# A change to a kernel

A Trainium2 kernel in Tile. Each change is traced through the code before it is run; then its result is given, and at the end why.

## The inputs

From the reference program:

~~~python
kernel_name = 'mk_recurrent_d1_jaxref_r4_6749d9'
~~~

The reference program's inputs, by name, type and shape:

~~~text
L0_attn_x: float32 [8, 512, 512]
L0_attn_Wq: float32 [512, 512]
L0_attn_bq: float32 [512]
L0_attn_Wk: float32 [512, 512]
L0_attn_bk: float32 [512]
L0_attn_Wv: float32 [512, 512]
L0_attn_bv: float32 [512]
L0_attn_Wo: float32 [512, 512]
L0_attn_bo: float32 [512]
L0_ffn_SU_ug: float32 [512]
L0_ffn_SU_dp: float32 [2048]
L0_ffn_Wscale_ug: float32 [4096]
L0_ffn_Wscale_dp: float32 [512]
L0_ffn_W_up: float32 [2048, 512]
L0_ffn_W_gate: float32 [2048, 512]
L0_ffn_W_down: float32 [512, 2048]
~~~

## The kernel

This version passes the check below. Lines that stand in the diff are not repeated here, as marked.

~~~python
from contextlib import ExitStack, contextmanager
import concourse.bass as bass
import concourse.tile as tile
from concourse import mybir
from concourse.masks import make_identity
from concourse._compat import with_exitstack
F32 = mybir.dt.float32
AF = mybir.ActivationFunctionType
ALU = mybir.AluOpType
PSUM = bass.MemoryType.PSUM
DRAM = bass.MemoryType.DRAM
P1, P2, P7, P3, P4, P5, P6 = range(7)
@with_exitstack
def kernel_body(
    ctx: ExitStack,
    tc: tile.TileContext,
    x: bass.AP,
    wq_t: bass.AP,
    wk_t: bass.AP,
    wv_t: bass.AP,
    wo_t: bass.AP,
    wup_t: bass.AP,
    wgate_t: bass.AP,
    wdown_t: bass.AP,
    cols: bass.AP,
    bo: bass.AP,
    wscale_dp: bass.AP,
    out: bass.AP,
):
    nc = tc.nc
    P = 128
    B, L, D = x.shape
    FF = wup_t.shape[1]
    KD = D // P
# ... lines 35 to 49 stand in the diff
    dram = ctx.enter_context(tc.tile_pool(name="dram", bufs=1, space=DRAM))
    @contextmanager
    def background(behind=150):
        at = tc.cur_priority
        tc.cur_priority = at + behind
        yield
        tc.cur_priority = at
    cols_sb = const.tile([P, cols.shape[1]], F32, tag="cols", name="cols_sb")
    offs = {}
    at = 0
    for name, n in (
        ("bq", KD), ("bk", KD), ("bv", KD), ("su_ug", KD),
        ("su_dp", NF), ("w_up", NF), ("w_gate", NF),
    ):
        offs[name] = at
        at += n
    def col(name, i, n=1):
        return cols_sb[:, offs[name] + i : offs[name] + i + n]
    bo_c = const.tile([P, KD], F32, tag="bo_c", name="bo_c")
    wsc_c = const.tile([P, KD], F32, tag="wsc_c", name="wsc_c")
    ident = const.tile([P, P], F32, tag="ident", name="ident")
    had = const.tile([P, P], F32, tag="had", name="had")
    ones = const.tile([P, 1], F32, tag="ones", name="ones")
    su_ug = const.tile([P, KD], F32, tag="su_ug", name="su_ug")
    su_dp = const.tile([P, NF], F32, tag="su_dp", name="su_dp")
    def load_x(b, t=None, parts=1):
        if t is None:
            t = xin.tile([P, NT, D], F32, tag="x", name=f"x_{b}")
        n = NT // parts
        for i in range(0, NT, n):
            nc.sync.dma_start(
                t[:, i : i + n], x[b, i * P : (i + n) * P, :].rearrange("(n p) d -> p n d", p=P)
            )
        return t
    def layernorm(b, xt, parts=1):
        n = NT // parts
        for i in range(0, NT, n):
            mv = small.tile([P, n, 2], F32, tag="mv", name=f"mv_{b}_{i}")
            for t in range(n):
                st = small.tile([P, 6], F32, tag="st", name=f"st_{b}_{i}_{t}")
                nc.vector.bn_stats(st, xt[:, i + t, :])
                nc.vector.bn_aggr(mv[:, t, :], st)
            rstd = small.tile([P, n], F32, tag="rstd", name=f"rstd_{b}_{i}")
            nc.vector.tensor_scalar(rstd, mv[:, :, 1], EPS, None, ALU.add)
            nc.scalar.activation(rstd, rstd, AF.Sqrt)
            nc.vector.reciprocal(rstd, rstd)
            for t in range(n):
                nc.vector.tensor_scalar(
                    xt[:, i + t, :], xt[:, i + t, :], mv[:, t, 0:1], rstd[:, t : t + 1],
                    ALU.subtract, ALU.mult,
                )
    def transposed(b, xt, xo):
        s = b % 2
        for t in range(NT):
# ... lines 104 to 123 stand in the diff
        eng.tensor_tensor(o[..., P4, :], o[..., P2, :], o[..., P6, :], ALU.subtract)
        eng.tensor_tensor(o[..., P7, :], o[..., P3, :], o[..., P7, :], ALU.subtract)
    def encode_weights(eng, w):
        eng.tensor_tensor(w[:, :, P5, :], w[:, :, P7, :], w[:, :, P4, :], ALU.add)
        eng.tensor_tensor(w[:, :, P6, :], w[:, :, P5, :], w[:, :, P1, :], ALU.subtract)
        eng.tensor_tensor(w[:, :, P3, :], w[:, :, P2, :], w[:, :, P6, :], ALU.subtract)
        eng.tensor_tensor(w[:, :, P7, :], w[:, :, P1, :], w[:, :, P7, :], ALU.subtract)
    kept = {}
    def new_w(name):
        return wpool.tile([P, 2, 7, P], F32, tag="w", name=f"w_{name}")
    def keep_w(name, w):
        d = dram.tile([P, 2 * 7 * P], F32, tag=f"d_{name}", name=f"d_{name}")
        nc.sync.dma_start(d, w.rearrange("p j s e -> p (j s e)"))
        kept[name] = d
        return w
    def stream_w(name):
# ... lines 140 to 176 stand in the diff
                nc.scalar.copy(s, p)
            else:
# ... lines 179 to 339 stand in the diff
        s = src.rearrange("p (a t h) e -> p a t (h e)", t=2, h=h)
        d = dst.rearrange("p (a t h) e -> p a t (h e)", t=2, h=h)
# ... lines 342 to 349 stand in the diff
                r[:, :, a * P : (a + 1) * P], src[:, c0 : c0 + P].rearrange("(c p) e -> p c e", p=P)
            )
        butterfly(nc.vector, r2, r, 2)
        butterfly(nc.vector, r, r2, 1)
        w = new_w(f"{name}_{f}")
        for b in range(2):
            p = ps.tile([P, 2, 2, P], F32, tag="t", name=f"pw_{name}_{f}_{b}")
            tc.keep_in_program_order(
                nc.tensor.matmul(
                    p.rearrange("p j a e -> p (j a e)"), had,
                    r[:, 2 * b : 2 * b + 2].rearrange("p c e -> p (c e)"), start=True, stop=True,
                )
            )
            for j in range(2):
                place = (slice(P1, P7 + 1, 2), slice(P2, P4 + 1, 3))[b]
                nc.scalar.activation(
                    w[:, j, place, :], p[:, j], AF.Copy, scale=su_ug[:, 2 * b + j : 2 * b + j + 1]
                )
# ... lines 368 to 376 stand in the diff
        butterfly(nc.vector, r2, r, 2)
        butterfly(nc.vector, r, r2, 1)
        return r
    def fold_down(o, r):
        for a in range(NF // 4):
            p = ps.tile([P, 4, P], F32, tag="t", name=f"pwd_{o}_{a}")
            tc.keep_in_program_order(
                nc.tensor.matmul(
                    p.rearrange("p c e -> p (c e)"), had,
                    r[:, 4 * a : 4 * a + 4].rearrange("p c e -> p (c e)"), start=True, stop=True,
                )
            )
            for c in range(4):
                nc.scalar.activation(
                    r[:, 4 * a + c], p[:, c], AF.Copy, scale=su_dp[:, 4 * a + c : 4 * a + c + 1]
                )
        nc.sync.dma_start(wd_f[:, o * P : (o + 1) * P].rearrange("(c p) e -> p c e", p=P), r)
    sources = {"q": wq_t, "k": wk_t, "v": wv_t, "o": wo_t}
    def first_w(m, g):
        if m == "gate":
            return folded_w(m, wgate_t, g)
# ... lines 398 to 417 stand in the diff
            p, m, g = queue.pop(0)
            ahead.append(((m, g), (first_w if p == 0 else later_w)(m, g)))
    def get_w(m, g):
        ask(3 if m == "down" or len(queue) < later else 2)
        key, w = ahead.pop(0)
# ... lines 423 to 429 stand in the diff
    nc.scalar.dma_start(wsc_c, wscale_dp.rearrange("(c p) -> p c", p=P))
    make_identity(nc, ident)
    had2 = const.tile([P, P], F32, tag="had2", name="had2")
    src = ident
    for i in range(7):
        dst = had if i % 2 == 0 else had2
        s = src.rearrange("p (a t h) -> p a t h", t=2, h=1 << i)
        d = dst.rearrange("p (a t h) -> p a t h", t=2, h=1 << i)
# ... lines 438 to 444 stand in the diff
    nc.vector.memset(ones, 1.0)
# ... lines 446 to 485 stand in the diff
    import concourse.bacc as bacc
    from concourse.bass_utils import run_bass_kernel_spmd
    a = {k[3:]: np.asarray(v) for k, v in inputs.items()}
    def columns(v):
        return v.reshape(-1, 128).T
    laid = {
        "x": a["attn_x"],
        "wq_t": a["attn_Wq"].T,
        "wk_t": a["attn_Wk"].T,
        "wv_t": a["attn_Wv"].T,
        "wo_t": a["attn_Wo"].T,
        "wup_t": a["ffn_W_up"].T,
        "wgate_t": a["ffn_W_gate"].T,
        "wdown_t": a["ffn_W_down"].T,
        "cols": np.concatenate(
            [
                columns(a[n])
                for n in (
                    "attn_bq", "attn_bk", "attn_bv", "ffn_SU_ug", "ffn_SU_dp", "ffn_Wscale_ug",
                )
            ],
            axis=1,
        ),
        "bo": a["attn_bo"],
        "wscale_dp": a["ffn_Wscale_dp"],
    }
    nc = bacc.Bacc("TRN2", target_bir_lowering=False, num_devices=1)
    arrays, args = {}, []
    for name, v in laid.items():
        v = np.ascontiguousarray(v)
        arrays[f"in_{name}_dram"] = v
        args.append(
            nc.dram_tensor(f"in_{name}_dram", v.shape, mybir.dt.from_np(v.dtype), kind="ExternalInput").ap()
        )
    args.append(nc.dram_tensor("out_0_dram", _OUT, F32, kind="ExternalOutput").ap())
    with tile.TileContext(nc) as tc:
        kernel_body(tc, *args)
    r = run_bass_kernel_spmd(nc, [arrays], core_ids=[0])
    return r.results[0]["out_0_dram"]
~~~

## The check

Each version is built for the chip and then run in the instruction-level simulator with its race detector on. The run must end, and the outputs must be finite and agree with the reference within bounds. A version can fail by a data race, a semaphore race, a deadlock, NaN or inf, wrong values, a read of memory that it has not written, or a refusal by the build. The simulator fills memory that was never written with NaN and refuses most reads of bytes that still belong to an earlier tile. Tile gives a tile its slot at its first write; tiles of one tag take their slots in the order in which the code first writes them, while other ready work may be reordered; a deadlock over slots is found when the kernel is built.

## Change 1, to the kernel above

~~~diff
--- before.py
+++ after.py
@@ -35,15 +35,16 @@
     NT = L // P
     NF = FF // P
     NG = NF // 2
+    NU = NG // 2
+    H = L // 2
     EPS = 1e-5
     QSCALE = 32 ** -0.5
     const = ctx.enter_context(tc.tile_pool(name="const", bufs=1))
     xop = ctx.enter_context(tc.tile_pool(name="xop", bufs=1))
-    hop = ctx.enter_context(tc.tile_pool(name="hop", bufs=4))
+    hop = ctx.enter_context(tc.tile_pool(name="hop", bufs=2))
     wpool = ctx.enter_context(tc.tile_pool(name="wpool", bufs=4))
     xin = ctx.enter_context(tc.tile_pool(name="xin", bufs=1))
-    keep = ctx.enter_context(tc.tile_pool(name="keep", bufs=1))
-    t4 = ctx.enter_context(tc.tile_pool(name="t4", bufs=8))
+    t8 = ctx.enter_context(tc.tile_pool(name="t8", bufs=6))
     snap = ctx.enter_context(tc.tile_pool(name="snap", bufs=6))
     small = ctx.enter_context(tc.tile_pool(name="small", bufs=2))
     ps = ctx.enter_context(tc.tile_pool(name="ps", bufs=2, space=PSUM))
@@ -104,20 +105,26 @@
             pt = ps.tile([P, KD, P], F32, tag="t", name=f"pt_{b}_{t}")
             for c in range(KD):
                 nc.tensor.transpose(pt[:, c, :], xt[:, t, c * P : (c + 1) * P], ident)
-            o = xo[:, :, :, t * P : (t + 1) * P]
+            q = 2 * (t // 2)
+            o = xo[:, :, q : q + 2, t % 2 * P : t % 2 * P + P]
             if s == 0:
-                nc.scalar.copy(
-                    o[:, :, P1 : P2 + 1].rearrange("p j h t -> p h j t"),
-                    pt.rearrange("p (h j) t -> p h j t", h=2),
-                )
+                nc.scalar.copy(o[:, P1 : P2 + 1], pt.rearrange("p (h j) t -> p h j t", h=2))
             else:
                 b12, b22 = pt[:, 0:2], pt[:, 2:4]
-                nc.scalar.copy(o[:, :, P3], b22)
-                nc.vector.tensor_tensor(o[:, :, P5], b12, o[:, :, P1], ALU.subtract)
-                nc.vector.tensor_tensor(o[:, :, P6], b22, o[:, :, P5], ALU.subtract)
-                nc.vector.tensor_tensor(o[:, :, P7], o[:, :, P3], b12, ALU.subtract)
+                nc.scalar.copy(o[:, P3], b22)
+                nc.vector.tensor_tensor(o[:, P5], b12, o[:, P1], ALU.subtract)
+                nc.vector.tensor_tensor(o[:, P6], b22, o[:, P5], ALU.subtract)
+                nc.vector.tensor_tensor(o[:, P7], o[:, P3], b12, ALU.subtract)
         if s == 1:
-            nc.vector.tensor_tensor(xo[:, :, P4], xo[:, :, P2], xo[:, :, P6], ALU.subtract)
+            o = xo[:, :, 0:4]
+            nc.vector.tensor_tensor(o[:, P4], o[:, P2], o[:, P6], ALU.subtract)
+    def inner_tokens(xo):
+        nc.vector.tensor_tensor(xo[:, :, P5], xo[:, :, P7], xo[:, :, P1], ALU.subtract)
+        nc.vector.tensor_tensor(xo[:, :, P6], xo[:, :, P3], xo[:, :, P5], ALU.subtract)
+        nc.vector.tensor_tensor(xo[:, :, P4], xo[:, :, P2], xo[:, :, P6], ALU.subtract)
+    def inner_t3(xo, factors):
+        for i in factors:
+            nc.vector.tensor_tensor(xo[:, i, P7], xo[:, i, P3], xo[:, i, P7], ALU.subtract)
     def encode_tokens(eng, o):
         eng.tensor_tensor(o[..., P5, :], o[..., P7, :], o[..., P1, :], ALU.subtract)
         eng.tensor_tensor(o[..., P6, :], o[..., P3, :], o[..., P5, :], ALU.subtract)
@@ -140,37 +147,54 @@
         w = new_w(name)
         nc.sync.dma_start(w.rearrange("p j s e -> p (j s e)"), kept[name])
         return w
-    def raw_w(name, src, r0, dr, c0, dc, eng):
+    def raw_w(name, src, n0, dn, step, c0, dc, eng):
         w = new_w(name)
         for a in range(2):
+            tiles = src[:, c0 + a * dc : c0 + a * dc + P].rearrange("(n p) e -> p n e", p=P)
             for b in range(2):
+                n = n0 + b * dn
                 place = (P1, P2, P7, P4)[2 * a + b]
-                nc.sync.dma_start(
-                    w[:, :, place, :],
-                    src[r0 + b * dr : r0 + b * dr + 2 * P, c0 + a * dc : c0 + a * dc + P].rearrange(
-                        "(j p) e -> p j e", p=P
-                    ),
-                )
+                nc.sync.dma_start(w[:, :, place, :], tiles[:, n : n + step + 1 : step])
         encode_weights(eng, w)
         return keep_w(name, w)
-    tail = []
-    def step():
-        if tail:
-            tail.pop(0)()
-    def flush():
-        while tail:
-            step()
-    def group(name, ws, os, dst, then, bias=(None, None), late=False, at_x=None, add=False, done=None):
+    def inner_w(u, i):
+        w = xin.tile([P, 2, 7, P], F32, tag="x", name=f"w2_{u}_{i}")
+        for lane, m in enumerate(("gate", "up")):
+            for a in range(2):
+                d = kept[f"{m}_{u + a * NU}"][:, :].rearrange("p (j s e) -> p j s e", j=2, s=7)
+                place = (slice(P1, P2 + 1), slice(P7, P4 + 1, 2))[a]
+                nc.sync.dma_start(w[:, lane, place, :], d[:, :, i, :])
+        encode_weights(nc.vector, w)
+        keep_w(f"gu_{u}_{i}", w)
+    agenda = []
+    now = [0, 0]
+    def at(place, fn):
+        agenda.append((now[0] + place, now[1], fn))
+        now[1] += 1
+    def advance(n):
+        now[0] += n
+        while agenda and min(agenda)[0] < now[0]:
+            step = min(agenda, key=lambda e: e[:2])
+            agenda.remove(step)
+            step[2]()
+    def drain():
+        advance(max([0] + [e[0] + 1 - now[0] for e in agenda]))
+    def bank(tag, name, n):
+        return ps.tile([P, n, L // n], F32, tag=tag, bufs={"px": 3, "py": 1, "pz": 2}[tag], name=f"{tag}_{name}")
+    def group(name, ws, rhs, dst, then, bias=(None, None), early=None, at_x=None, add=False, done=None):
         n = len(ws)
+        u = n
         def product(p, i, first, ks=None):
             for k in ks or range(n):
+                r = rhs(k, i)
                 nc.tensor.matmul(
-                    p, ws[k][:, i, :], os[k][:, i, :],
+                    p.rearrange("p a t -> p (a t)") if len(r.shape) == 2 else p, ws[k][:, i, :], r,
                     start=(first and k == 0), stop=(k == n - 1), skip_group_check=True,
                 )
-        def snapshot(p, what, i):
+        def snapshot(what, i):
             s = snap.tile([P, L], F32, tag="s", name=f"{what}_{name}")
             b = bias[min(i, 1)]
+            p = px.rearrange("p a t -> p (a t)")
             if add:
                 nc.vector.tensor_tensor(s, p, dst[i], ALU.add)
             elif b is None:
@@ -179,161 +203,279 @@
                 nc.scalar.activation(s, p, AF.Identity, bias=b)
             return s
         def output(i, s, p):
-            nc.vector.tensor_tensor(dst[i], s, p, ALU.add)
+            nc.vector.tensor_tensor(dst[i], s, p.rearrange("p a t -> p (a t)"), ALU.add)
             if done:
                 done(i)
-        px = ps.tile([P, L], F32, tag="px", name=f"px_{name}")
-        py = ps.tile([P, L], F32, tag="py", name=f"py_{name}")
-        pz = ps.tile([P, L], F32, tag="pz", name=f"pz_{name}")
-        if late:
-            product(px, P1, True, range(n - 1))
-            step()
-            product(py, P2, True, range(n - 1))
-            flush()
-            product(px, P1, True, range(n - 1, n))
-            product(py, P2, True, range(n - 1, n))
-        else:
-            product(px, P1, True)
+        px, py, pz = (bank(t, name, 2) for t in ("px", "py", "pz"))
+        sums = {}
+        def p1(ks=None):
+            product(px, P1, True, ks)
+            if ks is None or n - 1 in ks:
+                sums["a"] = snapshot("sa", 0)
+        def p2():
             product(py, P2, True)
-            step()
-        sa = snapshot(px, "sa", 0)
-        output(0, sa, py)
-        product(px, P6, False)
-        flush()
-        sb = snapshot(px, "sb", 1)
-        product(pz, P7, True)
-        product(px, P5, False)
-        sc = snapshot(px, "sc", 2)
-        output(2, sc, pz)
-        def last_x():
+            output(0, sums["a"], py)
+        def p6():
+            product(px, P6, False)
+            sums["b"] = snapshot("sb", 1)
+        def p7(ks=None):
+            product(pz, P7, True, ks)
+        def p5():
+            product(px, P5, False)
+            sums["c"] = snapshot("sc", 2)
+            output(2, sums["c"], pz)
+        def p3():
             product(px, P3, False)
             if at_x:
-                at_x(px)
-        def last_z():
+                at_x(px.rearrange("p a t -> p (a t)"))
+        def p4():
             product(pz, P4, False)
-            output(1, sb, pz)
+            output(1, sums["b"], pz)
             if then:
-                then(px)
-        tail.extend((last_x, last_z))
+                then(px.rearrange("p a t -> p (a t)"))
+        if early:
+            a, b = range(early), range(early, n)
+            at(0, lambda: p1(a))
+            at(u, lambda: p7(a))
+            late = max([u] + [e[0] - now[0] for e in agenda])
+            at(late, lambda: p1(b))
+            at(late, lambda: p7(b))
+            at(late, p6)
+            at(late + u, p2)
+            at(late + 2 * u, p5)
+        else:
+            at(0, p1)
+            at(u, p2)
+            at(3 * u, p6)
+            at(5 * u, p7)
+            at(6 * u, p5)
+        at(9 * u, p3)
+        at(11 * u, p4)
+        advance(7 * u)
+    def block_product(name, w, x, out, add, done):
+        px, py, pz = (bank(t, name, 2) for t in ("px", "py", "pz"))
+        sums = {}
+        def product(p, i, first):
+            for lane in range(2):
+                nc.tensor.matmul(
+                    p[:, lane], w[:, lane, i, :], x[:, i, :],
+                    start=(first and lane == 0), stop=True, skip_group_check=True,
+                )
+        def read(what, m, q):
+            s = snap.tile([P, 2, H], F32, tag="s", name=f"{what}_{name}")
+            if add is None:
+                nc.scalar.copy(s, px)
+            else:
+                nc.vector.tensor_tensor(s, px, add[:, m, :, q], ALU.add)
+            return s
+        def p1():
+            product(px, P1, True)
+            sums["a"] = read("sa", 0, 0)
+        def p2():
+            product(py, P2, True)
+            nc.vector.tensor_tensor(out[:, 0, :, 0], sums["a"], py, ALU.add)
+        def p7():
+            product(pz, P7, True)
+        def p6():
+            product(px, P6, False)
+            sums["b"] = read("sb", 1, 0)
+        def p5():
+            product(px, P5, False)
+            sums["c"] = read("sc", 1, 1)
+            nc.vector.tensor_tensor(out[:, 1, :, 1], sums["c"], pz, ALU.add)
+        def p3():
+            product(px, P3, False)
+            if add is None:
+                nc.scalar.copy(out[:, 0, :, 1], px)
+            else:
+                nc.vector.tensor_tensor(out[:, 0, :, 1], px, add[:, 0, :, 1], ALU.add)
+        def p4():
+            product(pz, P4, False)
+            nc.vector.tensor_tensor(out[:, 1, :, 0], sums["b"], pz, ALU.add)
+            if done:
+                done()
+        for place, fn in ((0, p1), (2, p2), (3, p7), (4, p6), (8, p5), (12, p3), (13, p4)):
+            at(place, fn)
+        advance(7)
+    def x_rhs(xo):
+        return lambda k, i: xo[:, i, k : k + 3 : 2, :]
     def attention(p, xo, get_w, between):
-        xs = [xo[:, 0], xo[:, 1]]
-        cos = []
+        co = hop.tile([P, 2, 7, L], F32, tag="h", name=f"co_{p}")
         n = iter(range(6))
         def project(m, g, then):
             w = get_w(m, g)
-            lo = t4.tile([P, 2, L], F32, tag="t", name=f"{m}lo_{p}_{g}")
-            hi = t4.tile([P, 2, L], F32, tag="t", name=f"{m}hi_{p}_{g}")
+            r = t8.tile([P, 2, 2, L], F32, tag="t", name=f"{m}_{p}_{g}")
             b = (col("b" + m, g), col("b" + m, g + 2))
             def whole(px):
-                nc.scalar.activation(lo[:, 1], px, AF.Identity, bias=b[0])
-                then((lo, hi))
-            group(f"{m}_{p}_{g}", [w[:, 0], w[:, 1]], xs, (lo[:, 0], hi[:, 0], hi[:, 1]), whole, b)
+                nc.scalar.activation(r[:, 0, 1], px, AF.Identity, bias=b[0])
+                then(r)
+            group(
+                f"{m}_{p}_{g}", [w[:, 0], w[:, 1]], x_rhs(xo),
+                (r[:, 0, 0], r[:, 1, 0], r[:, 1, 1]), whole, b,
+            )
             between(next(n))
-        def elu_plus_one(t, name):
-            neg = t4.tile([P, 2, L], F32, tag="t", name=f"neg_{name}")
-            nc.vector.tensor_scalar(neg, t, 0.0, None, ALU.min)
-            nc.scalar.activation(neg, neg, AF.Exp)
-            nc.vector.scalar_tensor_tensor(t, t, 0.0, neg, ALU.max, ALU.add)
+        def elu_plus_one(r, name):
+            neg = t8.tile([P, 2, 2, L], F32, tag="t", name=f"neg_{name}")
+            for h in range(2):
+                nc.vector.tensor_scalar(neg[:, h], r[:, h], 0.0, None, ALU.min)
+                nc.scalar.activation(neg[:, h], neg[:, h], AF.Exp)
+                nc.vector.scalar_tensor_tensor(r[:, h], r[:, h], 0.0, neg[:, h], ALU.max, ALU.add)
         def heads(g):
-            co = hop.tile([P, 7, L], F32, tag="h", name=f"co_{p}_{g}")
-            cos.append(co)
             phi = {}
-            def with_k(ks):
-                phi["k"] = ks
+            def with_k(k):
+                phi["k"] = k
+                elu_plus_one(k, f"k_{p}_{g}")
+            def with_v(v):
+                k = phi["k"]
                 for h in range(2):
-                    elu_plus_one(ks[h], f"k_{p}_{g}_{h}")
-            def with_v(vs):
-                ks = phi["k"]
-                for h in range(2):
-                    nc.gpsimd.tensor_tensor(vs[h], vs[h], ks[h], ALU.mult)
+                    nc.gpsimd.tensor_tensor(v[:, h], v[:, h], k[:, h], ALU.mult)
                     for s in range(2):
                         nc.vector.tensor_tensor_scan(
-                            ks[h][:, s], ones.to_broadcast([P, L]), vs[h][:, s], 0.0, ALU.mult, ALU.add
+                            k[:, h, s], ones.to_broadcast([P, L]), v[:, h, s], 0.0, ALU.mult, ALU.add
                         )
-            def with_q(qs):
-                ks = phi["k"]
+            def with_q(q):
+                k = phi["k"]
+                elu_plus_one(q, f"q_{p}_{g}")
                 for h in range(2):
-                    elu_plus_one(qs[h], f"q_{p}_{g}_{h}")
                     nc.vector.scalar_tensor_tensor(
-                        co[:, h : h + 3 : 2, :], ks[h], QSCALE, qs[h], ALU.mult, ALU.mult
+                        co[:, g, h : h + 3 : 2, :], k[:, h], QSCALE, q[:, h], ALU.mult, ALU.mult
                     )
-                encode_tokens(nc.gpsimd, co)
+                encode_tokens(nc.gpsimd, co[:, g])
             project("k", g, with_k)
             project("v", g, with_v)
             project("q", g, with_q)
         for g in range(2):
             heads(g)
-        return cos
-    def project_out(p, co, get_w, s_sb):
+        return co
+    def put_by(name, t):
+        d = dram.tile([P, 4 * L], F32, tag=f"d_{name}", name=f"d_{name}")
+        nc.sync.dma_start(d, t.rearrange("p o s t -> p (o s t)"))
+        kept[name] = d
+    def fetch(name):
+        t = t8.tile([P, 2, 2, L], F32, tag="t", name=name)
+        nc.sync.dma_start(t.rearrange("p o s t -> p (o s t)"), kept[name])
+        return t
+    def project_out(p, co, get_w):
         def out_tiles(g):
             w = get_w("o", g)
             b = (bo_c[:, g : g + 1], bo_c[:, g + 2 : g + 3])
+            r = t8.tile([P, 2, 2, L], F32, tag="t", name=f"o_{p}_{g}")
+            def whole(px):
+                nc.scalar.activation(r[:, 0, 1], px, AF.Identity, bias=b[0])
+                put_by(f"s_{p}_{g}", r)
             group(
-                f"o_{p}_{g}", [w[:, 0], w[:, 1]], co,
-                (s_sb[:, g, 0], s_sb[:, g + 2, 0], s_sb[:, g + 2, 1]),
-                lambda px: nc.scalar.activation(s_sb[:, g, 1], px, AF.Identity, bias=b[0]), b,
+                f"o_{p}_{g}", [w[:, 0], w[:, 1]], lambda k, i: co[:, k, i, :],
+                (r[:, 0, 0], r[:, 1, 0], r[:, 1, 1]), whole, b,
             )
         for g in range(2):
             out_tiles(g)
-    def hidden(p, f, xo, get_w):
-        xs = [xo[:, 0], xo[:, 1]]
+    def hidden(p, f, xo, ho, get_w):
         w = get_w("gate", f)
-        lo = t4.tile([P, 2, L], F32, tag="t", name=f"glo_{p}_{f}")
-        hi = t4.tile([P, 2, L], F32, tag="t", name=f"ghi_{p}_{f}")
+        g = t8.tile([P, 2, 2, L], F32, tag="t", name=f"g_{p}_{f}")
         def with_gate(px):
-            nc.scalar.activation(lo[:, 0], lo[:, 0], AF.Silu, scale=col("w_gate", f))
-            nc.scalar.activation(lo[:, 1], px, AF.Silu, scale=col("w_gate", f))
-            nc.scalar.activation(hi, hi, AF.Silu, scale=col("w_gate", f + NG))
-        group(f"gate_{p}_{f}", [w[:, 0], w[:, 1]], xs, (lo[:, 0], hi[:, 0], hi[:, 1]), with_gate)
+            nc.scalar.activation(g[:, 0, 0], g[:, 0, 0], AF.Silu, scale=col("w_gate", f))
+            nc.scalar.activation(g[:, 0, 1], px, AF.Silu, scale=col("w_gate", f))
+            nc.scalar.activation(g[:, 1], g[:, 1], AF.Silu, scale=col("w_gate", f + NG))
+        group(
+            f"gate_{p}_{f}", [w[:, 0], w[:, 1]], x_rhs(xo),
+            (g[:, 0, 0], g[:, 1, 0], g[:, 1, 1]), with_gate,
+        )
         w = get_w("up", f)
-        ulo = t4.tile([P, 1, L], F32, tag="u", bufs=2, name=f"ulo_{p}_{f}")
-        uhi = t4.tile([P, 2, L], F32, tag="t", name=f"uhi_{p}_{f}")
-        ho = hop.tile([P, 7, L], F32, tag="h", name=f"ho_{p}_{f}")
+        r = t8.tile([P, 2, 2, L], F32, tag="t", name=f"u_{p}_{f}")
         def with_up(px):
-            nc.gpsimd.tensor_tensor(ho[:, P1], lo[:, 0], ulo[:, 0], ALU.mult)
-            nc.vector.tensor_tensor(ho[:, P7], lo[:, 1], px, ALU.mult)
-            nc.gpsimd.tensor_tensor(ho[:, P2 : P3 + 1 : 2], hi, uhi, ALU.mult)
+            nc.gpsimd.tensor_tensor(ho[:, P1], g[:, 0, 0], r[:, 0, 0], ALU.mult)
+            nc.vector.tensor_tensor(ho[:, P7], g[:, 0, 1], px, ALU.mult)
+            nc.gpsimd.tensor_tensor(ho[:, P2 : P3 + 1 : 2], g[:, 1], r[:, 1], ALU.mult)
             encode_tokens(nc.gpsimd, ho)
-        group(f"up_{p}_{f}", [w[:, 0], w[:, 1]], xs, (ulo[:, 0], uhi[:, 0], uhi[:, 1]), with_up)
-        return ho
-    def down(p, half, hos, get_w, s_sb, d_sb):
+        group(
+            f"up_{p}_{f}", [w[:, 0], w[:, 1]], x_rhs(xo),
+            (r[:, 0, 0], r[:, 1, 0], r[:, 1, 1]), with_up,
+        )
+    def hidden_unit(p, u, xo, ho, get_w, last):
+        def new(name):
+            return t8.tile([P, 2, 2, 2, H], F32, tag="t", name=f"{name}_{p}_{u}")
+        def outer(i, out, add=None, done=None):
+            w = get_w("gu", (u, i))
+            block_product(f"gu_{p}_{u}_{i}", w, xo[:, i], out, add, done)
+        def whole(t, lane):
+            return t[:, :, lane].rearrange("p m q t -> p m (q t)")
+        def sub(eng, c, a, b):
+            eng.tensor_tensor(ho[:, :, c], ho[:, :, a], ho[:, :, b], ALU.subtract)
+        def gated(t, a, s, eng):
+            g = whole(t, 0)
+            for m in range(2):
+                nc.scalar.activation(g[:, m], g[:, m], AF.Silu, scale=col("w_gate", u + m * NU + a * NG))
+            eng.tensor_tensor(ho[:, :, (P1, P7, P2, P3)[2 * a + s]], g, whole(t, 1), ALU.mult)
+        eng = nc.vector if last else nc.gpsimd
+        ra, rv, ru1 = new("a"), new("v"), new("u1")
+        rest = {}
+        def with_u1():
+            rest["u3"] = r = new("u3")
+            for m in range(2):
+                nc.gpsimd.tensor_tensor(r[:, m], ru1[:, m], rv[:, m], ALU.add)
+        def with_r():
+            for m in range(2):
+                nc.gpsimd.tensor_tensor(rv[:, m], rv[:, m], rr[:, m], ALU.add)
+            gated(rv, 1, 1, nc.gpsimd)
+        def with_c12():
+            gated(rest["u3"], 0, 1, eng)
+            sub(eng, P5, P7, P1)
+            sub(eng, P6, P3, P5)
+            sub(eng, P7, P3, P7)
+        def with_c21():
+            gated(ru1, 1, 0, eng)
+            sub(eng, P4, P2, P6)
+        outer(P1, ra)
+        outer(P5, rv)
+        outer(P6, ru1, ra, with_u1)
+        outer(P2, ra, ra, lambda: gated(ra, 0, 0, nc.gpsimd))
+        rr = new("r")
+        outer(P7, rr, ru1, with_r)
+        while "u3" not in rest:
+            advance(1)
+        outer(P3, rest["u3"], rest["u3"], with_c12)
+        outer(P4, ru1, rr, with_c21)
+    def down(p, half, hos, get_w, ds, ss):
         def out_tiles(g):
             ws = [get_w("down", (g, 2 * half + k)) for k in range(2)]
             wl = [ws[k // 2][:, k % 2] for k in range(4)]
-            places = ((g, 0), (g + 2, 0), (g + 2, 1))
+            places = ((0, 0), (1, 0), (1, 1))
             eng = (nc.gpsimd, nc.vector)[g]
+            if half:
+                d, r = ds[g], ss[g]
+            else:
+                d = t8.tile([P, 2, 2, L], F32, tag="t", name=f"dn_{p}_{g}")
             def gated(o, s):
-                nc.scalar.activation(d_sb[:, o, s], d_sb[:, o, s], AF.Silu, scale=wsc_c[:, o : o + 1])
-                eng.tensor_tensor(s_sb[:, o, s], s_sb[:, o, s], d_sb[:, o, s], ALU.mult)
+                nc.scalar.activation(
+                    d[:, o, s], d[:, o, s], AF.Silu, scale=wsc_c[:, g + 2 * o : g + 2 * o + 1]
+                )
+                eng.tensor_tensor(r[:, o, s], r[:, o, s], d[:, o, s], ALU.mult)
             def at_x(px):
                 if half == 0:
-                    nc.scalar.copy(d_sb[:, g, 1], px)
+                    nc.scalar.copy(d[:, 0, 1], px)
                 else:
-                    nc.vector.tensor_tensor(d_sb[:, g, 1], d_sb[:, g, 1], px, ALU.add)
-                    gated(g, 1)
+                    nc.vector.tensor_tensor(d[:, 0, 1], d[:, 0, 1], px, ALU.add)
+                    gated(0, 1)
             group(
-                f"dn_{p}_{half}_{g}", wl, hos, [d_sb[:, o, s] for o, s in places], None,
-                late=(g == 0), at_x=at_x, add=(half == 1), done=(lambda i: gated(*places[i])) if half else None,
+                f"dn_{p}_{half}_{g}", wl, lambda k, i: hos[k // 2][:, k % 2, i, :],
+                [d[:, o, s] for o, s in places],
+                None if half else (lambda px: put_by(f"d_{p}_{g}", d)),
+                early=(None if g else 3 if p == 0 else 2), at_x=at_x, add=(half == 1),
+                done=(lambda i: gated(*places[i])) if half else None,
             )
         for g in range(2):
             out_tiles(g)
-    def load_y(p):
-        ys = {}
-        for s in (1, 0):
-            for h in range(NT // 2):
-                y = t4.tile([P, 2, D], F32, tag="t", name=f"y_{p}_{s}_{h}")
-                nc.sync.dma_start(
-                    y, x[2 * p + s, 2 * h * P : 2 * (h + 1) * P, :].rearrange("(n p) d -> p n d", p=P)
-                )
-                ys[s, h] = y
-        return ys
-    def finish(p, s_sb, ys):
+    def load_y(p, s):
+        y = t8.tile([P, NT, D], F32, tag="t", name=f"y_{p}_{s}")
+        nc.sync.dma_start(y, x[2 * p + s].rearrange("(n p) d -> p n d", p=P))
+        return y
+    def finish(p, ss, ys):
         for s in (1, 0):
             for t in range(NT):
-                y = ys[s, t // 2][:, t % 2]
+                y = ys[s][:, t]
                 pt = ps.tile([P, KD, P], F32, tag="t", name=f"po_{p}_{s}_{t}")
                 for o in range(KD):
-                    nc.tensor.transpose(pt[:, o, :], s_sb[:, o, s, t * P : (t + 1) * P], ident)
+                    nc.tensor.transpose(pt[:, o, :], ss[o % 2][:, o // 2, s, t * P : (t + 1) * P], ident)
                 nc.vector.tensor_tensor(y, y, pt.rearrange("p o t -> p (o t)"), ALU.add)
                 nc.sync.dma_start(out[2 * p + s, t * P : (t + 1) * P, :], y)
     def butterfly(eng, dst, src, h):
@@ -342,8 +484,8 @@
         eng.tensor_tensor(d[:, :, 0], s[:, :, 0], s[:, :, 1], ALU.add)
         eng.tensor_tensor(d[:, :, 1], s[:, :, 0], s[:, :, 1], ALU.subtract)
     def folded_w(name, src, f):
-        r = t4.tile([P, KD, 2 * P], F32, tag="t", name=f"r_{name}_{f}")
-        r2 = t4.tile([P, KD, 2 * P], F32, tag="t", name=f"r2_{name}_{f}")
+        rs = t8.tile([P, 2, KD, 2 * P], F32, tag="t", name=f"r_{name}_{f}")
+        r, r2 = rs[:, 0], rs[:, 1]
         for a in range(2):
             c0 = (a * NG + f) * P
             nc.sync.dma_start(
@@ -368,9 +510,8 @@
         encode_weights(nc.vector, w)
         return keep_w(f"{name}_{f}", w)
     wd_f = dram.tile([FF, D], F32, tag="wd_f", name="wd_f")
-    def butterflies_down(o):
-        rr = keep.tile([P, 2, NF, P], F32, tag="ds"[o % 2], name=f"rd_{o}")
-        r, r2 = rr[:, 0], rr[:, 1]
+    def butterflies_down(o, rs):
+        r, r2 = rs[:, o % 2], rs[:, 2]
         nc.sync.dma_start(r, wdown_t[:, o * P : (o + 1) * P].rearrange("(c p) e -> p c e", p=P))
         butterfly(nc.vector, r2, r, 8)
         butterfly(nc.vector, r, r2, 4)
@@ -398,20 +539,24 @@
         if m == "up":
             return folded_w(m, wup_t, g)
         if m == "down":
-            og, jp = g
-            return raw_w(f"down_{og}_{jp}", wd_f, jp * 2 * P, FF // 2, og * P, 2 * P, nc.vector)
-        return raw_w(f"{m}_{g}", sources[m], 0, 2 * P, g * P, 2 * P, nc.gpsimd)
+            og, u = g
+            return raw_w(f"down_{og}_{u}", wd_f, u, NG, NU, og * P, 2 * P, nc.vector)
+        return raw_w(f"{m}_{g}", sources[m], 0, 2, 1, g * P, 2 * P, nc.gpsimd)
     def later_w(m, g):
-        return stream_w(f"down_{g[0]}_{g[1]}" if m == "down" else f"{m}_{g}")
-    order = [(m, g) for g in range(2) for m in ("k", "v", "q")]
-    for f in range(NG):
-        order += [("gate", f), ("up", f)]
-        if f == 0:
-            order += [("o", 0), ("o", 1)]
-        if f % (NG // 2) == NG // 2 - 1:
-            order += [("down", (g, 2 * (2 * f // NG) + k)) for g in range(2) for k in range(2)]
-    queue = [(p, *key) for p in range(B // 2) for key in order]
-    later = len(queue) - len(order)
+        return stream_w(f"{m}_{g}" if m in ("q", "k", "v", "o") else f"{m}_{g[0]}_{g[1]}")
+    queue = []
+    for p in range(B // 2):
+        queue += [(p, m, g) for g in range(2) for m in ("k", "v", "q")]
+        for u in range(NU):
+            if p == 0:
+                queue += [(p, m, f) for f in (u, u + NU) for m in ("gate", "up")]
+            else:
+                queue += [(p, "gu", (u, i)) for i in (P1, P5, P6, P2, P7, P3, P4)]
+            if u == 0:
+                queue += [(p, "o", 0), (p, "o", 1)]
+            if u % 2:
+                queue += [(p, "down", (g, u - 1 + k)) for g in range(2) for k in range(2)]
+    later = len([key for key in queue if key[0]])
     ahead = []
     def ask(n):
         while queue and len(ahead) < n:
@@ -423,7 +568,8 @@
         assert key == (m, g), (key, m, g)
         return w
     xs = [
-        load_x(b, hop.tile([P, 7, D], F32, tag="h", name=f"x_{b}")[:, :NT], parts=2) for b in range(2)
+        load_x(b, hop.tile([P, 2, 7, D], F32, tag="h", name=f"x_{b}")[:, 0, :NT], parts=2)
+        for b in range(2)
     ]
     nc.scalar.dma_start(cols_sb, cols)
     nc.scalar.dma_start(bo_c, bo.rearrange("(c p) -> p c", p=P))
@@ -438,7 +584,7 @@
         nc.gpsimd.tensor_tensor(d[:, :, 0, :], s[:, :, 0, :], s[:, :, 1, :], ALU.add)
         nc.gpsimd.tensor_tensor(d[:, :, 1, :], s[:, :, 0, :], s[:, :, 1, :], ALU.subtract)
         src = dst
-    xo = xop.tile([P, 2, 7, L], F32, tag="xo", name="xo_0")
+    xo = xop.tile([P, 7, 7, H], F32, tag="xo", name="xo_0")
     for b in range(2):
         layernorm(b, xs[b], parts=2)
         transposed(b, xs[b], xo)
@@ -446,40 +592,66 @@
     nc.vector.tensor_scalar(su_ug, col("su_ug", 0, KD), D ** -0.5, None, ALU.mult)
     nc.vector.tensor_tensor(su_dp, col("su_dp", 0, NF), col("w_up", 0, NF), ALU.mult)
     nc.vector.tensor_scalar(wsc_c, wsc_c, FF ** -0.5, None, ALU.mult)
+    rs = hop.tile([P, 3, NF, P], F32, tag="h", name="rd")
     rd = {}
+    jobs = []
+    def prepare(n):
+        while jobs and n:
+            with background():
+                inner_w(*jobs.pop(0))
+            n -= 1
     def between(p, n):
         if p == 0:
             if 2 <= n:
                 fold_down(n - 2, rd[n - 2])
             if 1 <= n < 5:
                 with background():
-                    rd[n - 1] = butterflies_down(n - 1)
+                    rd[n - 1] = butterflies_down(n - 1, rs)
+        else:
+            prepare(3)
     for p in range(B // 2):
+        if p:
+            with background():
+                inner_tokens(xo)
         co = attention(p, xo, get_w, lambda n: between(p, n))
-        s_sb = keep.tile([P, KD, 2, L], F32, tag="s", name=f"s_{p}")
+        if p:
+            inner_t3(xo, (P1, P5, P6, P2, P7))
+            at(9, lambda: inner_t3(xo, (P3, P4)))
         more = p + 1 < B // 2
-        for half in range(2):
-            hos = []
-            for k in range(NG // 2):
-                hos.append(hidden(p, half * (NG // 2) + k, xo, get_w))
-                if half == 0 and k == 0:
-                    project_out(p, co, get_w, s_sb)
-                if more and half == 1 and k == 0:
-                    xs = [load_x(2 * p + 2), load_x(2 * p + 3)]
-                if more and half == 1 and k == 1:
-                    for s in range(2):
-                        layernorm(2 * p + 2 + s, xs[s])
-            if more and half == 1:
-                xo = xop.tile([P, 2, 7, L], F32, tag="xo", name=f"xo_{p + 1}")
+        hos = []
+        for u in range(NU):
+            ho = hop.tile([P, 2, 7, L], F32, tag="h", name=f"ho_{p}_{u}")
+            hos.append(ho)
+            if p == 0:
+                for m in range(2):
+                    hidden(p, u + m * NU, xo, ho[:, m], get_w)
+                    prepare(4)
+                    if u == 0 and m:
+                        project_out(p, co, get_w)
+                jobs += [(u, i) for i in (P1, P5, P6, P2, P7, P3, P4)]
+            else:
+                hidden_unit(p, u, xo, ho, get_w, u % 2 == 1)
+                if u == 0:
+                    project_out(p, co, get_w)
+            if more and u == 2:
+                xs = [load_x(2 * p + 2), load_x(2 * p + 3)]
                 for s in range(2):
-                    transposed(2 * p + 2 + s, xs[s], xo)
-            if half == 0:
-                d_sb = keep.tile([P, KD, 2, L], F32, tag="d", name=f"d_{p}")
-            else:
-                ys = load_y(p)
-            down(p, half, hos, get_w, s_sb, d_sb)
-        flush()
-        finish(p, s_sb, ys)
+                    layernorm(2 * p + 2 + s, xs[s])
+            if u == 1:
+                down(p, 0, hos, get_w, None, None)
+                hos = []
+        if more:
+            xo = xop.tile([P, 7, 7, H], F32, tag="xo", name=f"xo_{p + 1}")
+            for s in range(2):
+                transposed(2 * p + 2 + s, xs[s], xo)
+        ds, ss = [], []
+        for g in range(2):
+            ds.append(fetch(f"d_{p}_{g}"))
+            ss.append(fetch(f"s_{p}_{g}"))
+        ys = {s: load_y(p, s) for s in (1, 0)}
+        down(p, 1, hos, get_w, ds, ss)
+        drain()
+        finish(p, ss, ys)
 _OUT = (8, 512, 512)
 def kernel(**inputs):
     import numpy as np
~~~

### Trace

1. Hunks in order.
   - Pools: `hop` goes from 4 to 2 buffers with larger tiles, `keep` goes away, and `t8` has six slots.
   - `transposed` fills a 7x7 `xo`. `inner_tokens`, `inner_t3`, `raw_w` with a tile step, and `inner_w` in tag "x" are new.
   - `tail` becomes `agenda`. PSUM tags are `px` 3, `py` 1, `pz` 2. `block_product` and `hidden_unit` are new.
   - `put_by`/`fetch` go through DRAM. `folded_w` takes one tile, `butterflies_down` uses `rs`, and the queue and main loop change.

2. Space. The butterflies 8, 4, 2, 1 over NF tiles give NF=16, so NG=8, NU=4, H=256.
   - hop 2*28672=57344; xop 49*256*4=50176; wpool 28672; xin 8192; t8 6*8192=49152; snap 12288. Sum 205824.
   - const is near 1908 and small near 144, so about 207876 bytes before padding, against about 212,800. It fits.
   - PSUM: "t" 2 + 3 + 1 + 2 = 8 banks, exactly full.

3. Layout of `xo`. With q=0 or 2, the inner index is q+j, so inner 0..3 are (lo,j0), (lo,j1), (hi,j0), (hi,j1). `x_rhs` slices `k : k + 3 : 2`, giving 0,2 for k=0 and 1,3 for k=1: chunk k over both token halves. These are the slots P1, P2, P7, P3 that `inner_tokens` expects. Batch 1's `o[:, P4]` covers inner 0:4, and `inner_tokens` writes 4, 5, 6 before any inner use. No unwritten read.

4. Is raw P7 overwritten while attention still needs it? The last q group is advanced 14: p5 (place 12) is out, p3 (18) and p4 (22) remain at +4 and +8. They read outer P3 and P4 only. `inner_t3` at once takes P1, P5, P6, P2, P7; the other two are at +9. The lambda's late-bound `xo` runs within two block products, before rebinding. Closed.

5. Agenda mechanics. `min(agenda)` compares (place, counter), and counters are unique. The old integer `at` is used up before `def at`; `background` has its own. Down g=0 for p=0: the preceding up group's p4 is at +8, so late=8. `p1(b)` has the same place and a higher counter, so `ho` for k=3 is traced first. Early=3 needs `hos[1][:, 0]`, encoded during the m=1 gate group. For p>=1, `with_c21` is at +6, late=6, and early=2 touches only `hos[0]`. Order p6 (late), p2 (late+4), p5 (late+8), p3 (36) holds.

6. Flags in `block_product`. Lane 0 starts and clears the bank's bits; lane 1 has no start and lands on disjoint columns with clear bits, so it overwrites. The Trainium skill's PSUM page gives exactly this idiom. P6, P5, P3 then add with bits set in both lanes. Each VectorE op has one PSUM input, and no GpSimd op has a PSUM operand.

7. Algebra in `hidden_unit`. ra=M1, rv=M5, ru1=M1+M6, u3=M1+M6+M5, then ra=M1+M2 (c11), rr=M7+ru1, rv+rr (c22), u3+M3 (c12), ru1=M4+rr (c21). These match the combinations in `group`. Places: P6 reads ra at 14, 18, 22, 26; P2 overwrites those quarters at 23, 34, 29, 33, each later. ru1 is full at 27 and P7 reads from 28. rr is full at 41 and P4 reads from 42. P1 and P3 of `ho` are set at 34 and 41, before `with_c12` at 48. `rest["u3"]` exists at 27. Consistent.

8. Weights. `raw_w` down: tiles u+8b and u+8b+4; the last slice is 11:16:4, giving 11 and 15, inside 16. Lane k%2 is f=u+4(k%2), the same as `ho[:, m]`. `inner_w` places j0,j1 of tile u at P1,P2 and of u+4 at P7,P4. Jobs: seven per u; u=1,2,3 prepare 4+3 each, and the last seven go in p=1's `between` calls, three each. Every `gu_u_i` is in `kept` before it is asked. The queue order P1,P5,P6,P2,P7,P3,P4 equals the call order.

9. Deadlock on xin, one slot? The order is w2_0, w2_1, x_2, x_3, w2_2, w2_3. x_2 frees after `transposed(2)`, which needs xo_0 freed by the up_0_7 p3/p4. Those are traced later but read nothing from w2_2 or xo_1. w2_2 waits for x_3, and its weights are first consumed in p=1. No cycle.

10. hop order: x_0, x_1, rd, co_0, ho_0_0. rd frees after fold 3's DMA, traced before any ho write. co_0 frees after `project_out`, before ho_0_1 needs it. ho_0_2 waits for the first down, whose deferred parts need no later ho. rs halves alternate by o%2, one tile's dependencies covering reuse.

11. t8 at the pair end: ds0, ss0, ds1, ss1, y1, y0 are six live tiles. Pending are g and u (p=0) or ru1 and rr (p>=1), whose last users need none of the six. Both `put_by` results are traced before `fetch`, with all four quarters written. Nothing else in the tag is written until `finish`.

12. pz with two slots: dn g=1 holds pz over 48..72, block 1 over 59..69, block 2 wants one at 66. Three overlap in trace order. Does block 1's p4 depend on block 2's p7? No; p4 uses block 1's own w, x and sb, so block 2's p7 is only delayed. px overlap there is three with three slots (dn until 64). w slots: current, previous and two ahead make four; around down, only loads wait.

13. Forecast. The riskiest accesses are the in-place `inner_t3` and the oversubscribed pz. The first is closed by the +9 place, the second by the independence of p4. Space is near but under the limit. A pass is expected, with leftover risk in slot scheduling.

Verdict before the run: it passes the check (chance of passing: 80 in 100).

### Result

The version passed the check. It also gave the right result on a Trainium2 chip.

## Why change 1 passed

A near version read memory that it had not written, or went out of bounds:

~~~text
RuntimeError: Attempt to read data for sbuf tensor ho_0_1_976 (id: 107) accessed memory that's potentially conflicting with
  - co_0_240 (line 301, id: 35)
~~~

From that version to this one:

~~~diff
--- before.py
+++ after.py
@@ -123,6 +123,7 @@
         nc.vector.tensor_tensor(xo[:, :, P6], xo[:, :, P3], xo[:, :, P5], ALU.subtract)
         nc.vector.tensor_tensor(xo[:, :, P4], xo[:, :, P2], xo[:, :, P6], ALU.subtract)
-    def inner_t3(xo, i):
-        nc.vector.tensor_tensor(xo[:, i, P7], xo[:, i, P3], xo[:, i, P7], ALU.subtract)
+    def inner_t3(xo, factors):
+        for i in factors:
+            nc.vector.tensor_tensor(xo[:, i, P7], xo[:, i, P3], xo[:, i, P7], ALU.subtract)
     def encode_tokens(eng, o):
         eng.tensor_tensor(o[..., P5, :], o[..., P7, :], o[..., P1, :], ALU.subtract)
@@ -183,5 +184,5 @@
     def group(name, ws, rhs, dst, then, bias=(None, None), early=None, at_x=None, add=False, done=None):
         n = len(ws)
-        u = n / 2
+        u = n
         def product(p, i, first, ks=None):
             for k in ks or range(n):
@@ -237,9 +238,10 @@
             at(0, lambda: p1(a))
             at(u, lambda: p7(a))
-            at(u, lambda: p1(b))
-            at(u, lambda: p7(b))
-            at(2 * u, p6)
-            at(3 * u, p2)
-            at(4 * u, p5)
+            late = max([u] + [e[0] - now[0] for e in agenda])
+            at(late, lambda: p1(b))
+            at(late, lambda: p7(b))
+            at(late, p6)
+            at(late + u, p2)
+            at(late + 2 * u, p5)
         else:
             at(0, p1)
@@ -614,6 +616,6 @@
         co = attention(p, xo, get_w, lambda n: between(p, n))
         if p:
-            for i in range(7):
-                inner_t3(xo, i)
+            inner_t3(xo, (P1, P5, P6, P2, P7))
+            at(9, lambda: inner_t3(xo, (P3, P4)))
         more = p + 1 < B // 2
         hos = []
~~~

The easiest place to break is the first down group of p=0. Its fourth factor is `hos[1][:, 1]`, which is filled only by `with_up`, and that runs inside `p4` of group up_0_5.

With `u = n` and n=2, `p4` sits at 22 and the group advances 14, so it is still 8 ahead when down starts. `late = max([u] + [e[0] - now[0] for e in agenda])` gives 8. `at(late, lambda: p1(b))` has the same place as `p4` but a higher counter, so the write to `ho` is traced first.

The near version had `u = n / 2`. There `p4` sat at 11, the group advanced 7, and `p4` was 4 ahead. Down with n=4 had u=2, so `at(u, lambda: p1(b))` was traced at 2, before the write. `hop` has two slots, and ho_0_1 takes the one co_0 held. The message names exactly that pair: a read of ho_0_1 meets bytes of co_0. The k=3 matmul of `p1(b)` is the likely reader; the message names only the tiles. The deciding rule, that most reads of bytes still belonging to an earlier tile are refused, comes from the check.

The near version also overwrote slot P7 of factors P3 and P4 before the last q group's `p3` and `p4`, at +2 and +4 (not run). Here `at(9, ...)` follows +4 and +8.

The trace in hindsight. The forecast was right. Step 5 decided it: late=8 places `p1(b)` behind the up group's `p4`. Step 4 closed the other line the near version lacked, the delayed `inner_t3` for P3 and P4.

The space sum is 207876 bytes, about 5,000 under the limit of about 212,800, before padding. Step 2 left padding open. Steps 9 and 12 argued, before any build, that the single `xin` slot and the third overlapping `pz` tile cause no deadlock. The pass settles that this version builds and ends. The chip's right result is separate evidence for its values there.

To carry over. When stages are deferred through an agenda, compare the remaining place of the stage that writes a buffer with the place of each new reader, and repeat the comparison wherever the group size changes the unit.
